# A change to a kernel

A Trainium2 kernel in raw Bass. Each change is traced through the code before it is run; then its result is given, and at the end why.

## The inputs

The reference program's inputs, by name, type and shape:

~~~text
x: float32 [64, 32, 128]
ctx_1024: float32 [64, 257, 128]
mask_BxS2_bk0: bool [64, 257]
L0_xattn_w_q: float32 [128, 128]
L0_xattn_w_kv: float32 [128, 256]
L0_xattn_w_proj: float32 [128, 128]
L0_xattn_w_rel: float32 [1, 16]
L0_attn_in_proj_w: float32 [512, 128]
L0_attn_dt_projs_weight: float32 [4, 256]
L0_attn_dt_projs_bias: float32 [4]
L0_attn_x_proj_w: float32 [2052, 256]
L0_attn_A: float32 [4, 128, 2]
L0_attn_D: float32 [4]
L0_attn_norm_B_w: float32 [256]
L0_attn_norm_C_w: float32 [256]
L0_attn_out_proj_w: float32 [128, 256]
L0_ffn_ln_gamma: float32 [128]
L0_ffn_ln_beta: float32 [128]
L0_ffn_mu: float32 [128, 16, 16]
L0_ffn_scale: float32 [1]
L0_ffn_w1: float32 [16, 128, 32]
L0_ffn_b1: float32 [16, 32]
L0_ffn_w2: float32 [16, 32, 128]
L0_ffn_b2: float32 [16, 128]
L1_xattn_Wq: float32 [128, 128]
L1_xattn_bq: float32 [128]
L1_xattn_Wk: float32 [128, 128]
L1_xattn_bk: float32 [128]
L1_xattn_Wv: float32 [128, 128]
L1_xattn_bv: float32 [128]
L1_xattn_Wo: float32 [128, 128]
L1_xattn_bo: float32 [128]
L1_attn_w_q: float32 [16, 64, 128]
L1_attn_w_k: float32 [16, 64, 128]
L1_attn_w_v: float32 [16, 64, 128]
L1_attn_w_o: float32 [1024, 128]
L1_ffn_tile_sigs: float32 [8, 128]
L1_ffn_W: float32 [8, 128, 128]
L1_ffn_b: float32 [8, 128]
~~~

## The kernel

This version passes the check below. Parts that the changes do not touch are left out, as marked.

~~~python
from contextlib import ExitStack
import numpy as np
import concourse.bass as bass
from concourse import mybir
F32 = mybir.dt.float32
U8 = mybir.dt.uint8
ALU = mybir.AluOpType
ACT = mybir.ActivationFunctionType
AX = mybir.AxisListType
P = 128
D = 128
B, N, S = 64, 32, 257
NB = P // N
T = B // NB
# ... lines 15 to 20 left out
    def sb(self, name, shape, dt=F32):
        return self.stack.enter_context(self.nc.sbuf_tensor(name, shape, dt))
# ... lines 23 to 34 left out
def later(n, first=0):
    return not isinstance(n, int) or n > first
def bc(ap, shape):
    return ap.broadcast_to(shape)
# ... lines 39 to 56 left out
def cross_attention_weights(k, d, ident):
    G, HG = 4, 4
    w_kv, pack = k.sb("xa_wkv", [P, 2 * D]), k.sb("xa_pack", [P, 3 * D + B + 5 * G + S + G * HG])
    at = [0]
    def part(n):
# ... lines 62 to 64 left out
        part(n) for n in (B, D, D, HG, HG, G, S, G * HG, HG, NB, P))
    first = [(w_kv[:, :], d["xa_wkv"]), (pack[:, :], d["xa_pack"])]
    return (w_kv, last_t, w_q, w_p, head_mask, q_mask, w_rel, rel, own_head, own_row, own_b, rep), first
def cross_attention(nc, d, weights, xres, ident, mv, rstd, nmr):
    G, HG = 4, 4
# ... lines 70 to 73 left out
    NT = B
    V0 = S
    with ExitStack() as stack:
# ... lines 77 to 109 left out
        q_ready, kcol_ready, kv_mm, kv_ready, s_mm, s_ready = (
            sem(n) for n in ("q_ready", "kcol_ready", "kv_mm", "kv_ready", "s_mm", "s_ready"))
        exp_ready, rinv_ready, prob_ready, plast_ready, pt_mm, pt_ready, pv_mm = (
            sem(n) for n in ("exp_ready", "rinv_ready", "prob_ready", "plast_ready", "pt_mm", "pt_ready", "pv_mm"))
        plt_mm, plt_ready, pvs_ready, out_mm, res_ready, stats_ready, moments_ready, mv_ready = (
            sem(n) for n in ("plt_mm", "plt_ready", "pvs_ready", "out_mm", "res_ready",
                             "stats_ready", "moments_ready", "mv_ready"))
# ... lines 117 to 121 left out
        def ahead(t, j, b, by):
            b += by
            return t + b // NB, (j + b // NB) % 2, b % NB
        def inside(t, b):
            return not isinstance(t, int) or 0 <= NB * t + b < NT
        def pairs(eng, slot):
# ... lines 128 to 131 left out
                for j in range(2):
                    for b in range(NB):
                        slot(i, j, b)
# ... lines 135 to 142 stand in the diff
        def _(sp):
            for r in range(R):
                sp.dma_start(ctx_t[:, r, :], ctx_b[:, r, :]).then_inc(ctx_in[r], 16)
# ... lines 146 to 152 left out
        def _(pe):
            def keys_values(t, j, b):
# ... lines 155 to 166 left out
            def scores(t, j, b):
# ... lines 168 to 172 left out
                if later(n):
                    pe.wait_ge(s_ready, G * n)
# ... lines 175 to 179 left out
            def turn(t, j, b):
                n, r = NB * t + b, ring(j, b)
                pe.wait_ge(prob_ready, n + 1)
                if later(n):
                    pe.wait_ge(pt_ready, n)
                for c in range(C):
                    for g in range(G):
                        last = nc.tensor.transpose(t_ps[:, c, g * P:g * P + P],
                                                   prob[:, r, g, c * P:c * P + P], ident[:, :])
                last.then_inc(pt_mm, 1)
# ... lines 190 to 201 left out
            def turn_last(t, j):
                pe.wait_ge(plast_ready, t + 1)
                pe.sem_inc(pe_past, 1)
                cols = p_last[:, j, :, :, :, :].rearrange("p u b g h -> p (u b g h)")
                for m in range(4):
                    last = nc.tensor.matmul(plt_ps[quarters(m), :], cols[:, quarters(m)], rep, start=True, stop=True)
                last.then_inc(plt_mm, 1)
            def project(t, i):
                pe.wait_ge(pvs_ready, HG * t + HG)
                pe.wait_ge(wv_ready, i + 1)
                pe.wait_ge(plt_ready, t + 1)
# ... lines 213 to 223 left out
                last.then_inc(xnt_mm, 1)
            def queries(q):
                pe.wait_ge(xnt_ready, q + 1)
# ... lines 227 to 255 stand in the diff
            last.then_inc(klast_mm, 1)
            keys_values(0, 0, 0)
            pe.wait_ge(id_in, 16)
# ... lines 259 to 262 left out
            keys_values(0, 0, 1)
# ... lines 264 to 270 left out
            scores(0, 0, 0)
            queries(1)
            turn_rows(2)
            keys_values(0, 0, 2)
            scores(0, 0, 1)
            queries(2)
            turn_rows(3)
# ... lines 278 to 283 stand in the diff
        def _(act):
            nc.scalar.preload_act_table(ACT.Sqrt)
            def roots(q):
# ... lines 287 to 295 left out
                if q >= 2:
                    act.wait_ge(qt_mm, q - 1)
                nc.scalar.copy(xn_t[:, q % 2, :], t_ps[:, q % 2, :]).then_inc(xnt_ready, 1)
# ... lines 299 to 310 stand in the diff
                                         accum_out=rsum[:, r, g:g + 1]).then_inc(exp_ready, 1)
            def turn(t, j, b):
                n = NB * t + b
                act.wait_ge(pt_mm, n + 1)
                if later(n, 1):
                    act.wait_ge(pv_mm, n - 1)
                nc.scalar.copy(p_t[:, b % 2, :, :], t_ps[:, :, :]).then_inc(pt_ready, 1)
# ... lines 318 to 326 stand in the diff
            act.wait_ge(klast_mm, 1)
            nc.scalar.copy(kv_last[:, :, :].rearrange("p a b -> p (a b)"), pv_ps[:, 0:2 * B]).then_inc(klast_ready, 1)
# ... lines 329 to 336 left out
            exps(0, 0, 0)
            queries(1)
            rows(2)
            exps(0, 0, 1)
# ... lines 341 to 346 left out
        def _(dve):
# ... lines 348 to 368 left out
            def copy_keys_values(t, j, b):
                n, r = NB * t + b, ring(j, b)
                dve.wait_ge(kv_mm, n + 1)
                if later(n, 7):
                    dve.wait_ge(pv_mm, n - 7)
                nc.vector.tensor_copy(kvs[:, r, :].rearrange("p (a s) -> p a s", a=2)[:, :, 0:SP_],
                                      kv_ps[:, :].rearrange("p (a s) -> p a s", a=2)).then_inc(kv_ready, 1)
            def scores(t, j, b):
                n, r = NB * t + b, ring(j, b)
                if later(n, 3):
                    dve.wait_ge(exp_ready, G * (n - 3))
                dve.wait_ge(s_mm, n + 1)
                dve.sem_inc(dve_past, 1)
                for g in range(G):
                    nc.vector.tensor_tensor_reduce(out=s_sb[:, b, g, :], in0=s_ps[:, g, 0:S], in1=nbias[:, g, :],
                                                   scale=1.0, scalar=3e38, op0=ALU.add, op1=ALU.min,
                                                   accum_out=nmax[:, r, g:g + 1]).then_inc(s_ready, 1)
# ... lines 386 to 399 left out
            def spread_last(t):
                dve.wait_ge(plt_mm, t + 1)
                if later(t):
                    dve.wait_ge(out_mm, t)
                nc.vector.tensor_tensor(pl_blk[:, :, :], plt_ps.rearrange("p (b q) -> p b q", b=NB),
                                        bc(own_b.rearrange("p (b o) -> p b o", o=1), (P, NB, N)), ALU.mult).then_inc(plt_ready, 1)
            def residual(t):
                dve.wait_ge(out_mm, t + 1)
                nc.vector.tensor_tensor(tile_at(xres, t), tile_at(xres, t), out_ps, ALU.add).then_inc(res_ready, 1)
            def output_stats(t):
                dve.wait_ge(res_ready, t + 1)
                dve.sem_inc(dve_past, 1)
                nc.vector.bn_stats(stats[:, :], tile_at(xres, t)).then_inc(stats_ready, 1)
            def output_moments(t):
                dve.wait_ge(stats_ready, t + 1)
                if later(t):
                    dve.wait_ge(mv_ready, t)
                dve.sem_inc(dve_past, 1)
                nc.vector.bn_aggr(moments[:, :], stats[:, :]).then_inc(moments_ready, 1)
            def keep_moments(t):
                dve.wait_ge(moments_ready, t + 1)
                nc.vector.tensor_copy(tile_at(mv, t), moments[:, :]).then_inc(mv_ready, 1)
# ... lines 422 to 445 stand in the diff
            dve.wait_ge(w_in, W_IN)
            for g in range(G):
                nc.vector.tensor_scalar(nbias[:, g, :], rel, w_rel[:, g:g + 1], None, ALU.mult).then_inc(nbias_ready, 1)
            input_stats(2)
            copy_keys_values(0, 0, 0)
            normalise(1)
            input_stats(3)
            copy_keys_values(0, 0, 1)
            dve.wait_ge(nbias_ready, G)
            scores(0, 0, 0)
            normalise(2)
            copy_keys_values(0, 0, 2)
# ... lines 458 to 465 stand in the diff
            keep_moments(T - 1)
        @block.gpsimd
        def _(pool):
            def scale(t, j, b):
                n, r = NB * t + b, ring(j, b)
                pool.wait_ge(rinv_ready, n + 1)
                nc.gpsimd.tensor_tensor(prob[:, r, :, :], prob[:, r, :, :],
                                        bc(rinv[:, r, :].rearrange("p (g o) -> p g o", o=1), (P, G, S)),
                                        ALU.mult).then_inc(prob_ready, 1)
            def last_column(t, j):
# ... lines 476 to 479 left out
                nc.gpsimd.tensor_tensor(p_last[:, j, j, :, :, :], bc(prob[:, NB * j:NB * j + NB, :, SP_:S], (P, NB, G, HG)),
                                        bc(own_row.rearrange("p (o u h) -> p o u h", o=1, u=1), (P, NB, G, HG)),
# ... lines 482 to 487 left out
            def queries(t, j):
                nc.gpsimd.tensor_tensor(q_blk[:, NB * j:NB * j + NB, :, :],
                                        bc(tile_at(q_all, t).rearrange("p (b o q) -> p b o q", b=NB, o=1), (P, NB, HG, N)),
                                        bc(q_mask.rearrange("p (o h u) -> p o h u", o=1, u=1), (P, NB, HG, N)),
# ... lines 492 to 496 left out
            def slot(i, j, b):
                t = i * 2 + j
                if inside(t, b + 1):
                    scale(*ahead(t, j, b, 1))
                if b == 0 and j == 1:
                    last_weights(i)
                if b == 2:
                    last_column(t, j)
                if b == 3 and inside(t + 2, 0):
                    last_keys(t + 2, j)
                    queries(t + 2, j)
            pool.wait_ge(w_in, W_IN)
# ... lines 509 to 511 left out
            nc.gpsimd.tensor_tensor(v_last_x[:, :, :], bc(kv_last[:, 1, :].rearrange("p (b o) -> p b o", o=1), (P, B, G * HG)),
                                    bc(own_head.rearrange("p (o h) -> p o h", o=1), (P, B, G * HG)), ALU.mult).then_inc(vlx_ready, 1)
# ... lines 514 to 522 left out
def state_space_weights(k, d):
    H = 4
    w_in, w_x, w_out = k.sb("ss_win", [P, 4 * P]), k.sb("ss_wx", [P, 2, 2, 2, H, P]), k.sb("ss_wout", [P, 2, D])
    w_dt = k.sb("ss_wdt", [P, 2, 2 * H])
    dt_bias = k.sb("ss_dtb", [P, H])
    a_in, nb, ncw, d_col = k.sb("ss_a", [P, H, 2]), k.sb("ss_nb", [P, 2]), k.sb("ss_nc", [P, 2]), k.sb("ss_d", [P, 2])
    loads = [(w_in[:, :], d["ss_win"]), (w_x[:, :, :, :, :, :], d["ss_wx"]), (w_out[:, :, :], d["ss_wout"]),
             (w_dt[:, :, 0:H], d["ss_wdt"]), (w_dt[:, :, H:2 * H], d["ss_ind"]),
             (dt_bias[:, :], d["ss_dtb"].broadcast_to((P, H))), (a_in[:, :, :], d["ss_a"]),
             (nb[:, :], d["ss_nb"]), (ncw[:, :], d["ss_nc"]), (d_col[:, :], d["ss_d"])]
    return (w_in, w_x, w_out, w_dt, dt_bias, a_in, nb, ncw, d_col), loads
def state_space(nc, d, weights, xres, ident, mv, rstd, nmr):
    H, SUB, Q = 4, 2, 512
    CH = 2
    CT = T // CH
# ... lines 538 to 544 stand in the diff
        sem = lambda name: k.sem("ss_" + name)
        (w_in, w_x, w_out, w_dt, dt_bias, a_in, nb, ncw, d_col), w_ld, W_LD = weights
        a_sq, a_abs, a_m2r, a_2i = k.sb("ss_asq", [P, H, 2]), k.sb("ss_aabs", [P, H]), k.sb("ss_am2r", [P, H]), k.sb("ss_a2i", [P, H])
        ones, eps6, one = k.sb("ss_ones", [P, P]), k.sb("ss_eps", [P, 1]), k.sb("ss_one", [P, 1])
        xs, sz = k.sb("ss_xs", [P, 2, CN]), k.sb("ss_sz", [P, 2, CN])
        a_r, a_i = k.sb("ss_ar", [P, H, CN]), k.sb("ss_ai", [P, 2, H, CN])
        w, v, c_pl = k.sb("ss_w", [P, 2, H, CN]), k.sb("ss_v", [P, 2, H, CN]), k.sb("ss_c", [P, 2, H, CN])
# ... lines 552 to 558 stand in the diff
        def part(n):
            at[0] += n
            return room[:, at[0] - n:at[0]]
        xn = [part(P) for _ in range(2)]
        xnt = part(CN)
        m_b, d_b, r_b = ([part(Q) for _ in range(2)] for _ in range(3))
        dg_t, dg_s = ([part(Q).rearrange("p (t n) -> p t n", t=TS) for _ in range(2)] for _ in range(2))
        ss_b = [part(Q) for _ in range(SUB)]
        bank = [k.ps(f"ss_bank{i}", [P, Q]) for i in range(8)]
# ... lines 568 to 582 stand in the diff
        block = stack.enter_context(nc.Block())
        def span(s):
            return slice(s * Q, s * Q + Q)
        def steps(plane):
            dims = "r h" if len(plane.shape) == 4 else "h"
            return plane.rearrange(f"p {dims} (b l) -> p {dims} b l", l=N)
        @block.tensor
        def _(pe):
            pe.wait_ge(set_ready, 7)
            with pe.Fori(0, CH) as c:
# ... lines 593 to 596 left out
                for s in range(SUB):
                    pe.wait_ge(xnt_ready, SUB * c + s + 1)
                    for j in range(4):
# ... lines 600 to 602 left out
                        nc.tensor.matmul(bank[2 + n % 4][:, :], w_in[:, j * P:j * P + P], xnt[:, span(s)],
# ... lines 604 to 645 left out
                for s in range(SUB):
                    pe.wait_ge(ssb_ready, SUB * c + s + 1)
# ... lines 648 to 650 left out
                for u in range(U):
# ... lines 652 to 654 left out
                    if u >= 4:
                        pe.wait_ge(w_ready, U * c + u - 3)
# ... lines 657 to 659 left out
                    last.then_inc(sbc_mm, 1)
                def c_square_sums(u):
                    s, h = units[u]
                    for r in range(2):
                        pe.wait_ge(c_ready, 4 * (U * c + u) + 2 * r + 1)
                        last = nc.tensor.matmul(bank[4 + 2 * s + h // 2][64 * (h % 2):64 * (h % 2) + 64, :], ones[:, 0:64],
                                                sq[:, r, :], start=(r == 0), stop=(r == 1))
                    last.then_inc(ssc_mm, 1)
                pe.wait_ge(w_ready, U * (c + 1))
                pe.wait_ge(a_i_ready, U * (c + 1))
                for u, (s, h) in enumerate(units):
                    if u >= 2:
                        pe.wait_ge(c_ready, 4 * (U * c + u - 1))
                    for r in range(2):
                        for kb in range(2):
                            last = nc.tensor.matmul(bank[2 * (u % 2) + r][:, :], w_x[:, kb, 1, r, h, :], xs[:, kb, span(s)],
                                                    start=(kb == 0), stop=(kb == 1))
                        last.then_inc(c_mm, 1)
                    if u >= 1:
                        c_square_sums(u - 1)
                c_square_sums(U - 1)
# ... lines 681 to 690 stand in the diff
                        last.then_inc(y_mm, 1)
                for s in range(SUB):
                    pe.wait_ge(y_ready, 2 * SUB * c + 2 * s + 2)
                    pe.wait_ge(rc_ready, 4 * (c + 1))
# ... lines 695 to 698 left out
                    last.then_inc(o_mm, 1)
        @block.scalar
        def _(act):
# ... lines 702 to 705 left out
            with act.Fori(0, CH) as c:
                nc.scalar.preload_act_table(ACT.Silu)
                act.wait_ge(chunk_done, c + 1)
                for s in range(SUB):
                    act.wait_ge(xnt_mm, CT * c + TS * s + TS)
                    nc.scalar.copy(xnt[:, span(s)], bank[s][:, :]).then_inc(xnt_ready, 1)
                for s in range(SUB):
                    for j in range(4):
                        act.wait_ge(in_mm, U * c + 4 * s + j + 1)
                        nc.scalar.activation((xs if j < 2 else sz)[:, j % 2, span(s)], bank[2 + j][:, :],
# ... lines 716 to 733 left out
                for u, (s, h) in enumerate(units):
# ... lines 735 to 742 left out
                    else:
                        for sub in range(SUB):
                            act.wait_ge(ssb_mm, U * c + H * sub + H)
# ... lines 746 to 750 left out
                    if u >= 1:
                        s1, h1 = units[u - 1]
                        act.wait_ge(a_i_ready, U * c + u)
                        nc.scalar.mul(a_i[:, 0, h1, span(s1)], a_i[:, 1, h1, span(s1)], -1.0).then_inc(a_n_ready, 1)
                for s in range(SUB):
                    act.wait_ge(sst_mm, SUB * c + s + 1)
# ... lines 757 to 761 left out
                nc.scalar.mul(a_i[:, 0, H - 1, span(SUB - 1)], a_i[:, 1, H - 1, span(SUB - 1)], -1.0).then_inc(a_n_ready, 1)
                act.wait_ge(sc_ready, c + 1)
                for u in range(1, U, 2):
                    s, h = units[u]
                    if u >= 2:
                        act.wait_ge(sbc_mm, U * c + u - 1)
# ... lines 768 to 770 left out
                act.wait_ge(sbc_mm, U * (c + 1))
                act.wait_ge(a_r_ready, U * (c + 1))
                for u, (s, h) in enumerate(units):
                    j = u % 2
                    for r in range(2):
                        act.wait_ge(c_mm, 2 * (U * c + u) + r + 1)
                        if u >= 1:
                            act.wait_ge(ssc_mm, U * c + u)
                        nc.scalar.activation(sq[:, r, :], bank[2 * j + r][:, :], ACT.Square).then_inc(c_ready, 1)
                        nc.scalar.activation(c_pl[:, r, h, span(s)], bank[2 * j + r][:, :], ACT.Copy,
                                             scale=ncw[:, r:r + 1]).then_inc(c_ready, 1)
                for q in range(4):
                    act.wait_ge(ssc_mm, U * c + 2 * q + 2)
                    nc.scalar.activation(rc[:, q, :], bank[4 + q][:, :], ACT.Ln, bias=eps6[:, :], scale=1.0 / (2 * P)).then_inc(rc_ready, 1)
                act.wait_ge(rc_ready, 4 * (c + 1))
                for q in range(4):
                    last = nc.scalar.activation(rc[:, q, :], rc[:, q, :], ACT.Exp, scale=-0.5)
                last.then_inc(yr_ready, 1)
            nc.scalar.preload_act_table(ACT.Sqrt)
        @block.vector
        def _(dve):
# ... lines 792 to 804 left out
            with dve.Fori(0, CH) as c:
# ... lines 806 to 816 left out
                nc.vector.tensor_copy(tx[:, :, :], small[:, :, H:2 * H]).then_inc(x1_ready, 1)
# ... lines 818 to 827 left out
                def decay(u):
# ... lines 829 to 832 left out
                    nc.vector.scalar_tensor_tensor(r_b[j], d_b[j], 2.0, r_b[j], ALU.subtract, ALU.mult, reverse0=True).then_inc(r_ready, 1)
                    dve.wait_ge(r_ready, U * c + u + 1)
                    nc.vector.scalar_tensor_tensor(a_r[:, h, span(s)], m_b[j], 1.0, r_b[j], ALU.subtract, ALU.mult, reverse0=True).then_inc(a_r_ready, 1)
                    nc.vector.scalar_tensor_tensor(a_i[:, 1, h, span(s)], bank[6 + j][:, :], a_2i[:, h:h + 1], r_b[j],
# ... lines 837 to 841 left out
                dve.wait_ge(rbx_ready, c + 1)
                nc.vector.tensor_tensor(sc[:, :, :], tx[:, :, :], rb[:, :, :], ALU.mult).then_inc(sc_ready, 1)
# ... lines 844 to 855 stand in the diff
                                            bc(bank[u % 4][:, :].rearrange("p (o n) -> p o n", o=1), (P, 2, Q)), ALU.mult).then_inc(w_ready, 1)
                    if u >= 1:
                        next_sum(u - 1)
                next_sum(U - 1)
                dve.wait_ge(a_n_ready, U * (c + 1))
                dve.wait_ge(v_ready, 4 * VH * (c + 1))
                half = [slice(0, CB // 2), slice(CB // 2, CB)]
                chain = (va, vb)
                ws, vs, ar_s, ai_s = steps(w[:, :, :, :]), steps(v[:, :, :, :]), steps(a_r[:, :, :]), steps(a_i[:, :, :, :])
                def col(ap, q, at):
                    ap = ap[:, :, 0:VH, half[q], at] if len(ap.shape) == 5 else ap[:, 0:VH, half[q], at]
                    return ap if isinstance(at, int) else ap.squeeze(len(ap.shape) - 1)
                def step(l, g_plane, g_at, at):
                    base = 4 * N * c + 4 * l
                    for q in range(2):
                        if g_plane is vs:
                            dve.wait_ge(chain[q], base)
                        g = col(g_plane, q, g_at)
                        nc.vector.tensor_tensor(t1v[:, q], bc(col(ar_s, q, at).unsqueeze(1), (P, 2, VH, CB // 2)),
                                                g, ALU.mult).then_inc(chain[q], 1)
                        nc.vector.tensor_tensor(t2v[:, q], col(ai_s, q, at), g[:, ::-1], ALU.mult).then_inc(chain[q], 1)
                    for q in range(2):
                        dve.wait_ge(chain[q], base + 1)
                        nc.vector.tensor_tensor(col(vs, q, at), col(vs, q, at), t1v[:, q], ALU.add).then_inc(chain[q], 1)
                    for q in range(2):
                        dve.wait_ge(chain[q], base + 3)
                        nc.vector.tensor_tensor(col(vs, q, at), col(vs, q, at), t2v[:, q], ALU.add).then_inc(chain[q], 1)
                step(0, ws, 0, 0)
# ... lines 884 to 906 stand in the diff
                    for pair in range(2):
                        q = 2 * s + pair
                        dve.wait_ge(y_mm, U * c + 2 * q + 2)
                        nc.vector.tensor_tensor(rc[:, q, :], bank[q][:, :], rc[:, q, :], ALU.mult).then_inc(yr_done, 1)
                    for pair in range(2):
                        q = 2 * s + pair
                        dve.wait_ge(yr_done, 4 * c + q + 1)
                        nc.vector.scalar_tensor_tensor(xs[:, pair, span(s)], rc[:, q, :], d_col[:, pair:pair + 1],
                                                       sz[:, pair, span(s)], ALU.add, ALU.mult).then_inc(y_ready, 1)
                for s in range(SUB):
                    dve.wait_ge(o_mm, SUB * c + s + 1)
                    rows = xres[:, bass.ds(c * CT + s * TS, TS), :]
                    nc.vector.tensor_tensor(rows, rows, bank[4 + s][:, :].rearrange("p (t n) -> p t n", t=TS), ALU.add).then_inc(res_ready, 1)
                for i in range(CT):
                    dve.wait_ge(res_ready, SUB * c + i // TS + 1)
                    dve.sem_inc(dve_past, 1)
                    nc.vector.bn_stats(stats[:, i, :], tile_at(xres, c * CT + i)).then_inc(stats_ready, 1)
                for i in range(CT):
                    dve.wait_ge(stats_ready, CT * c + i + 1)
                    dve.sem_inc(dve_past, 1)
                    nc.vector.bn_aggr(moments[:, i, :], stats[:, i, :]).then_inc(moments_ready, 1)
                dve.wait_ge(moments_ready, CT * (c + 1))
                nc.vector.tensor_copy(mv[:, bass.ds(c * CT, CT), :], moments[:, :, :]).then_inc(chunk_done, 1)
        @block.gpsimd
        def _(pool):
            pool.wait_ge(w_ld, W_LD)
            with pool.Fori(0, CH) as c:
                pool.wait_ge(chunk_done, c + 1)
                def diagonals(dst, src, u, done, mm):
# ... lines 936 to 938 left out
                    nc.gpsimd.tensor_tensor(dst[u % 2], bc(ident[:, :].rearrange("p (o n) -> p o n", o=1), (P, TS, P)),
                                            bc(src[:, TS * s:TS * s + TS, h:h + 1], (P, TS, P)), ALU.mult).then_inc(done, 1)
# ... lines 941 to 943 left out
                for q in range(4):
                    s, pair = q // 2, q % 2
                    if q == 0:
                        pool.wait_ge(in_ready, U * (c + 1))
                    nc.gpsimd.tensor_tensor(sz[:, pair, span(s)], sz[:, pair, span(s)], xs[:, pair, span(s)], ALU.mult).then_inc(sz_ready, 1)
# ... lines 949 to 980 stand in the diff
             (beta[:, :], d["mo_beta"].broadcast_to((P, D))), (scale[:, :], d["mo_scale"].broadcast_to((P, 1)))]
    return (mu, gamma, beta, scale), loads
def expert_layers_weights(k, d):
    E, HID, G, C = 16, 32, 4, 2
# ... lines 985 to 998 left out
def expert_scores(nc, weights, joining, joined, xres, ident, mv, rstd, nmr, x1, disp, comb_t, ones):
    C, SLOTS = 2, 256
    with ExitStack() as stack:
# ... lines 1002 to 1028 left out
        HG = 4
        m_mm, m_ready, w_mm, w_ready = (sem(n) for n in ("m_mm", "m_ready", "w_mm", "w_ready"))
# ... lines 1031 to 1033 left out
        def _(pe):
# ... lines 1035 to 1038 left out
            for q in range(4):
# ... lines 1040 to 1045 left out
                if q >= 2:
                    pe.wait_ge(w_ready, q - 1)
# ... lines 1048 to 1067 left out
            def turn(t, j):
# ... lines 1069 to 1082 left out
            pe.wait_ge(w_ready, 4)
# ... lines 1084 to 1086 left out
            def slot(t, j):
                if not isinstance(t, int) or t + 2 < T:
                    turn_x(t + 2, j)
                turn(t, j)
                if not isinstance(t, int) or t + 2 < T:
                    logits(t + 2, j)
            slots(pe, slot)
        @block.scalar
        def _(act):
# ... lines 1096 to 1120 left out
            def exps(t, j):
                act.wait_ge(mx_ready, t + 1)
                if later(t, 1):
                    act.wait_ge(ct_mm, t - 1)
                nc.scalar.activation(comb[:, j, :], l_ps[:, j, 0:SLOTS], ACT.Exp, bias=mx[:, j:j + 1],
                                     accum_out=sm[:, j:j + 1]).then_inc(exp_ready, 1)
                act.wait_ge(sub_ready, t + 1)
                nc.scalar.activation(disp_t[:, j, :], disp_t[:, j, :], ACT.Exp).then_inc(expt_ready, 1)
# ... lines 1129 to 1138 left out
            def slot(t, j):
                if not isinstance(t, int) or t + 2 < T:
                    xut(t + 2, j)
                if not isinstance(t, int) or t + 1 < T:
                    exps(t + 1, 1 - j)
                out(t, j)
            slots(act, slot)
        @block.vector
        def _(dve):
# ... lines 1148 to 1164 left out
            for q in range(4):
                four = x1[:, 4 * q:4 * q + 4, :]
                dve.wait_ge(x1_ready, q + 1)
                nc.vector.tensor_tensor(four, four, bc(gamma[:, :].unsqueeze(1), (P, 4, D)), ALU.mult).then_inc(xg_ready, 1)
            for q in range(4):
                four = x1[:, 4 * q:4 * q + 4, :]
                dve.wait_ge(xg_ready, q + 1)
                nc.vector.tensor_tensor(four, four, bc(beta[:, :].unsqueeze(1), (P, 4, D)), ALU.add).then_inc(xn_ready, 1)
# ... lines 1173 to 1178 left out
            for q in range(4):
                dve.wait_ge(w_mm, q + 1)
                nc.vector.tensor_copy(w_vo[:, :, q, :], lt_ps[:, q % 2, :].rearrange("p (h c) -> p h c", h=HG)).then_inc(w_ready, 1)
# ... lines 1182 to 1192 left out
            def maxima(t, j):
# ... lines 1194 to 1203 left out
                nc.vector.tensor_tensor(disp_t[:, j, :].rearrange("p (e n) -> p e n", n=N), lt,
                                        bc(mxt[:, j, :].unsqueeze(2), (P, C * NB, N)), ALU.subtract).then_inc(sub_ready, 1)
            def scales(t, j):
# ... lines 1207 to 1211 left out
                part = disp_t[:, j, :].rearrange("p (e n) -> p e n", n=N)
                nc.vector.tensor_reduce(smt[:, j, :], part, AX.X, ALU.add).then_inc(smt_ready, 1)
# ... lines 1214 to 1222 left out
            def slot(t, j):
                if not isinstance(t, int) or t + 1 < T:
                    maxima(t + 1, 1 - j)
                if not isinstance(t, int) or t + 3 < T:
                    unit(t + 3, 1 - j)
                if not isinstance(t, int) or t + 1 < T:
                    scales(t + 1, 1 - j)
            slots(dve, slot)
        @block.gpsimd
        def _(pool):
            for t in range(T):
                nc.gpsimd.memset(disp[:, t, :], 0.0).then_inc(zero_ready, 1)
            def slot(t, j):
                pool.wait_ge(rst_ready, t + 1)
                part = disp_t[:, j, :].rearrange("p (e n) -> p e n", n=N)
                nc.gpsimd.tensor_tensor(part, part, bc(rst[:, j, :].unsqueeze(2), (P, C * NB, N)), ALU.mult).then_inc(dt_ready, 1)
            slots(pool, slot)
def slots(eng, slot, last=4):
# ... lines 1241 to 1247 left out
def expert_layers(nc, d, weights, ctx, xres, mv, xn, disp, comb_t):
    E, SL, HID, C = 16, 16, 32, 2
    G, EG = 4, 4
    with ExitStack() as stack:
# ... lines 1252 to 1262 left out
        (zero_ready, xs_ready, cs_ready, in_mm, in_ready, h_mm, pre_ready, h_ready, so_mm, so_ready, out_mm,
         res_ready, st_ready, mo_ready, past_v, past_g) = (sem(n) for n in (
# ... lines 1265 to 1273 left out
        def _(pe):
# ... lines 1275 to 1290 left out
            def combine(t, j):
                pe.wait_ge(so_ready, 2 * t + 2)
                pe.wait_ge(cs_ready, t + 1)
                if later(t):
                    pe.wait_ge(res_ready, t)
# ... lines 1296 to 1303 left out
            def second(t):
                for q in range(2):
                    pe.wait_ge(h_ready, EG * (t + 1))
# ... lines 1307 to 1314 left out
            def slot(t, j):
                hidden(t)
                if not isinstance(t, int) or t + 1 < T:
                    gather(t + 1, 1 - j)
                if later(t):
                    combine(t - 1, 1 - j)
                second(t)
# ... lines 1322 to 1327 left out
        def _(act):
# ... lines 1329 to 1334 left out
            def hidden(t):
# ... lines 1336 to 1338 left out
                for e in range(EG):
                    rows = slice(HID * e, HID * e + HID)
                    nc.scalar.activation(h_blk[rows, :, :, e, :], pre[rows, :, :, :], ACT.Gelu).then_inc(h_ready, 1)
# ... lines 1342 to 1350 left out
        def _(dve):
# ... lines 1352 to 1356 left out
            def bias(t):
                dve.wait_ge(h_mm, t + 1)
                if later(t):
                    dve.wait_ge(h_ready, EG * t)
# ... lines 1361 to 1369 left out
            def residual(t):
                dve.wait_ge(out_mm, t + 1)
                nc.vector.tensor_tensor(tile_at(xres, t), tile_at(xres, t), out_ps[:, 0:D], ALU.add).then_inc(res_ready, 1)
                statistics(nc, dve, t, xres, mv, stats, moments, res_ready, st_ready, mo_ready, past_v)
# ... lines 1374 to 1376 left out
            def slot(t, j):
                bias(t)
                if not isinstance(t, int) or t + 2 < T:
                    stage(t + 2, j)
                if later(t):
                    residual(t - 1)
                slots_out(t)
# ... lines 1384 to 1422 left out
def masked_attention(nc, d, weights, xres, ident, mv, rstd, nmr):
    KEYS, C = S - 1, (S - 1) // P
    NORM = -float(D) ** -0.5
    TP, U = 2, T // 2
    with ExitStack() as stack:
# ... lines 1428 to 1456 left out
        def steps(eng, slot, last=2):
            slot(0, 0)
            slot(1, 1)
            with eng.Fori(1, (U - last) // 2) as i:
                for j in range(2):
                    slot(i * 2 + j, j)
            for u in range(U - last, U):
                slot(u, u % 2)
# ... lines 1465 to 1478 left out
        def _(pe):
# ... lines 1480 to 1497 left out
            def scores(u, j):
                pe.wait_ge(qk_ready, u + 1)
                pe.wait_ge(ctxt_in[j], nth(u, j) * (LD // 2))
                for i in range(TP):
                    if later(u):
                        pe.wait_ge(skeep_ready, TP * (u - 1) + i + 1)
                    for b in range(NB):
                        last = nc.tensor.matmul(s_ps[N * b:N * b + N, i, 0:S], qk_t[:, i, N * b:N * b + N],
                                                ctx_t[:, j, i * NB + b, :], start=True, stop=True)
                    last.then_inc(s_mm, 1)
# ... lines 1508 to 1516 left out
            def turn_last(u, j):
                pe.wait_ge(plast_ready, u + 1)
                if later(u):
                    pe.wait_ge(plt_ready, u)
                if later(u, 1):
                    pe.wait_ge(res_ready, u - 1)
                for i in range(TP):
                    last = nc.tensor.transpose(l_ps[0:NB, i * P:i * P + P], p_last[:, j, i, :], ident[:, :])
                last.then_inc(plt_mm, 1)
# ... lines 1526 to 1583 left out
        def _(act):
# ... lines 1585 to 1599 left out
            def exps(u, j):
                if later(u, 1):
                    act.wait_ge(pt_mm, u - 1)
                    act.wait_ge(plast_ready, u - 1)
                    act.wait_ge(rinv_ready, u - 1)
                for i in range(TP):
                    act.wait_ge(sall_ready, TP * u + i + 1)
                    nc.scalar.activation(prob[:, j, i, :], s_all[:, j, i, :], ACT.Exp, bias=smin[:, j, i:i + 1], scale=-1.0,
                                         accum_out=rsum[:, j, i:i + 1]).then_inc(exp_ready, 1)
# ... lines 1609 to 1623 left out
            def slot(u, j):
                last_rows(u)
                if more(u):
                    queries(u + 2)
                    query_keys(u + 2)
                turn_c(u)
                values(u)
                if not isinstance(u, int) or u + 3 < U:
                    xnt(u + 3)
                if more(u):
                    exps(u + 2, j)
# ... lines 1635 to 1649 left out
        def _(dve):
# ... lines 1651 to 1657 left out
            def scores(u, j):
# ... lines 1659 to 1697 left out
            def residual(u):
                dve.wait_ge(out_mm, u + 1)
                nc.vector.tensor_tensor(xres[:, bass.ds(u * TP, TP), :], x_bo[:, bass.ds(u * TP, TP), :],
                                        l_ps[:, 0:TP * D].rearrange("p (i c) -> p i c", i=TP), ALU.add).then_inc(res_ready, 1)
# ... lines 1702 to 1744 left out
            def slot(u, j):
                last_column(u, j)
                if more(u):
                    masks_of(u + 2, j)
# ... lines 1749 to 1770 left out
def causal_attention(nc, d, weights, xres, ident, mv, rstd, nmr):
    H, G, HG = 16, 4, 4
    with ExitStack() as stack:
# ... lines 1774 to 1792 left out
        def _(pe):
# ... lines 1794 to 1812 left out
            def scores(t, j):
                pe.wait_ge(z_ready, G * t + G)
                if later(t):
                    pe.wait_ge(masked_ready, t)
                for b in range(NB):
                    last = nc.tensor.matmul(s_ps[N * b:N * b + N, :], xn_t[:, j, N * b:N * b + N], z[:, j, :, N * b:N * b + N],
                                            start=True, stop=True)
                last.then_inc(s_mm, 1)
# ... lines 1821 to 1861 left out
        def _(act):
# ... lines 1863 to 1875 left out
            def exps(t, j):
                act.wait_ge(sub_ready, t + 1)
                if later(t, 1):
                    act.wait_ge(pt_mm, t - 1)
                nc.scalar.activation(prob[:, j, :, :], s_sb[:, :, :], ACT.Exp).then_inc(exp_ready, 1)
# ... lines 1881 to 1885 left out
            def slot(t, j):
                exps(t, j)
                if not isinstance(t, int) or t + 1 < T:
                    turn_x(t + 1, 1 - j)
                    for g in range(G):
                        sources(t + 1, 1 - j, g)
                turn_p(t)
# ... lines 1893 to 1898 left out
        def _(dve):
# ... lines 1900 to 1904 left out
            def scores(t):
# ... lines 1906 to 1928 left out
            def residual(t):
                dve.wait_ge(out_mm, t + 1)
                nc.vector.tensor_tensor(tile_at(xres, t), tile_at(xres, t), o_ps[:, 0:D], ALU.add).then_inc(res_ready, 1)
                statistics(nc, dve, t, xres, mv, stats, moments, res_ready, st_ready, mo_ready, past_v)
# ... lines 1933 to 1956 left out
def routed_linear(nc, d, weights, xres, ident, mv, rstd, nmr):
    E, HALF = 8, 4
    STEPS = HALF + 1
    with ExitStack() as stack:
# ... lines 1961 to 1968 left out
        part = k.sb("rl_part", [P, 2, HALF + 1, D])
# ... lines 1970 to 2038 left out
            def slot(t, j):
                if not isinstance(t, int) or t + 2 < T:
                    stage(t + 2, j)
                parts(t, j)
# ... lines 2043 to 2086 left out
            def slot(t, j):
                add(t, j)
                if later(t):
                    finish(t - 1, 1 - j)
# ... lines 2091 to 2219 left out
~~~

## The check

Each version is built for the chip and then run in the instruction-level simulator with its race detector on. The run must end, and the outputs must be finite and agree with the reference within bounds. A version can fail by a data race, a semaphore race, a deadlock, NaN or inf, wrong values, a read of memory that it has not written, or a refusal by the build. The simulator fills memory that was never written with NaN and refuses most reads of bytes that still belong to an earlier tile.

## Change 1, to the kernel above

~~~diff
--- before.py
+++ after.py
@@ -135,8 +135,8 @@
             for j in range(2):
                 for b in range(NB):
                     slot(T // 2 - 1, j, b)
-            slot(T // 2, 0, 0)
-            slot(T // 2, 0, 1)
+            for b in range(3):
+                slot(T // 2, 0, b)
         def quarters(i):
             return slice(N * i, N * i + N)
         @block.sync
@@ -227,29 +227,30 @@
                 if q:
                     pe.wait_ge(qt_ready, q)
                 nc.tensor.matmul(pv_ps[:, :], w_q, xn_t[:, q % 2, :], start=True, stop=True).then_inc(qt_mm, 1)
+            def banks_read(t, b):
+                pe.wait_ge(s_ready, G * (NB * t + b + 4) if inside(t, b + 3) else G * NT)
             def slot(i, j, b):
                 t = i * 2 + j
-                n = NB * t + b
-                if inside(t, b + 4):
-                    keys_values(*ahead(t, j, b, 4))
+                if inside(t, b):
+                    turn(t, j, b)
                 if inside(t, b - 1):
                     values(*ahead(t, j, b, -1))
-                if b == 1 and later(t):
-                    pe.wait_ge(s_ready, G * n + 3 * G if inside(t, b + 2) else G * NT)
+                if inside(t, b + 5):
+                    keys_values(*ahead(t, j, b, 5))
+                if b == 0 and later(t):
+                    banks_read(t, b)
+                    if later(t, 1):
+                        pe.wait_ge(res_ready, t - 1)
+                    turn_last(t - 1, 1 - j)
+                if b == 2 and later(t):
+                    banks_read(t, b)
                     project(t - 1, i if j else i - 1)
-                if b == 3 and inside(t, b):
-                    pe.wait_ge(s_ready, G * n + 3 * G if inside(t, b + 2) else G * NT)
-                    if later(t):
+                if inside(t, b + 4):
+                    if b == 1 and later(t):
+                        pe.wait_ge(plt_ready, t)
+                    if b == 3 and later(t):
                         pe.wait_ge(res_ready, t)
-                    turn_last(t, j)
-                if inside(t, b):
-                    turn(t, j, b)
-                if inside(t, b + 3):
-                    if b == 0 and later(t):
-                        pe.wait_ge(plt_ready, t)
-                    if b == 2 and later(t):
-                        pe.wait_ge(res_ready, t)
-                    scores(*ahead(t, j, b, 3))
+                    scores(*ahead(t, j, b, 4))
             pe.wait_ge(w_in, W_IN)
             for i in range(2):
                 last = nc.tensor.matmul(pv_ps[:, i * B:i * B + B], w_kv[:, i * D:i * D + D], last_t, start=True, stop=True)
@@ -278,6 +279,8 @@
             keys_values(0, 0, 3)
             scores(0, 0, 2)
             queries(3)
+            keys_values(1, 1, 0)
+            scores(0, 0, 3)
             pe.wait_ge(qt_ready, NQ)
             pairs(pe, slot)
         @block.scalar
@@ -299,12 +302,12 @@
             def queries(q):
                 act.wait_ge(qt_mm, q + 1)
                 nc.scalar.copy(q_all[:, QT * q:QT * q + QT, :].rearrange("p t n -> p (t n)"), pv_ps[:, :]).then_inc(qt_ready, 1)
-            def exps(t, j, b):
+            def exps(t, j, b, groups=range(G)):
                 n, r = NB * t + b, ring(j, b)
                 if later(n, 7):
                     act.wait_ge(pt_mm, n - 7)
                     act.wait_ge(prob_ready, n - 7)
-                for g in range(G):
+                for g in groups:
                     act.wait_ge(s_ready, G * n + g + 1)
                     nc.scalar.activation(prob[:, r, g, :], s_sb[:, b, g, :], ACT.Exp,
                                          bias=nmax[:, r, g:g + 1], scale=-1.0,
@@ -318,9 +321,11 @@
             def slot(i, j, b):
                 t = i * 2 + j
                 if inside(t, b + 2):
-                    exps(*ahead(t, j, b, 2))
+                    exps(*ahead(t, j, b, 2), range(G // 2))
                 if inside(t, b):
                     turn(t, j, b)
+                if inside(t, b + 2):
+                    exps(*ahead(t, j, b, 2), range(G // 2, G))
             act.wait_ge(eps_set, 1)
             roots(0)
             roots(1)
@@ -422,24 +427,24 @@
             def slot(i, j, b):
                 t = i * 2 + j
                 before = later(t)
-                if inside(t, b + 4):
-                    copy_keys_values(*ahead(t, j, b, 4))
                 if inside(t, b + 1):
                     inverse(*ahead(t, j, b, 1))
                 if b == 0 and before:
                     gather_values(t - 1)
+                if inside(t, b + 5):
+                    copy_keys_values(*ahead(t, j, b, 5))
+                if b == 0 and later(t, 1):
+                    output_moments(t - 2)
+                if inside(t, b + 4):
+                    scores(*ahead(t, j, b, 4))
+                if b == 0 and before:
+                    spread_last(t - 1)
+                if b == 1 and later(t, 1):
+                    keep_moments(t - 2)
+                if b == 2 and before:
+                    residual(t - 1)
                 if b == 3 and before:
-                    output_moments(t - 1)
-                if inside(t, b + 3):
-                    scores(*ahead(t, j, b, 3))
-                if b == 1 and before:
-                    residual(t - 1)
-                if b == 2 and before:
                     output_stats(t - 1)
-                if b == 3:
-                    spread_last(t)
-                if b == 3 and before:
-                    keep_moments(t - 1)
             input_stats(0)
             input_stats(1)
             normalise(0)
@@ -458,8 +463,10 @@
             scores(0, 0, 1)
             normalise(3)
             copy_keys_values(0, 0, 3)
+            scores(0, 0, 2)
             inverse(0, 0, 0)
-            scores(0, 0, 2)
+            copy_keys_values(1, 1, 0)
+            scores(0, 0, 3)
             pairs(dve, slot)
             output_stats(T - 1)
             output_moments(T - 1)
@@ -538,7 +545,7 @@
     CB, CN = B // CH, B * N // CH
     TS = CT // SUB
     U = SUB * H
-    VH = H - 1
+    VH = H
     units = [(s, h) for s in range(SUB) for h in range(H)]
     with ExitStack() as stack:
         k = Scope(nc, stack)
@@ -552,7 +559,6 @@
         sq, rc = k.sb("ss_sq", [P, 2, Q]), k.sb("ss_rc", [P, 4, Q])
         x1, dta, dt, tau, tx, rb, sc = (k.sb("ss_" + n, [P, CT, H]) for n in ("x1", "dta", "dt", "tau", "tx", "rb", "sc"))
         t1v, t2v = k.sb("ss_t1v", [P, 2, 2, VH, CB // 2]), k.sb("ss_t2v", [P, 2, 2, VH, CB // 2])
-        t1p, t2p = k.sb("ss_t1p", [P, 2, CB]), k.sb("ss_t2p", [P, 2, CB])
         stats, moments = k.sb("ss_stats", [P, CT, 6]), k.sb("ss_moments", [P, CT, 2])
         room = c_pl[:, :, :, :].rearrange("p r h n -> p (r h n)")
         at = [0]
@@ -568,15 +574,15 @@
         (a_sq_ready, a_sum_ready, set_ready, chunk_done, xn_ready, xnt_mm, xnt_ready, in_mm, in_ready,
          small_mm, x1_ready, soft_ready, dt_ready, tau_ready, dgt_ready, tau_mm, m_ready, d1_ready, r0_ready,
          rt_ready, r_ready, a_r_ready, a_i_ready, a_n_ready, b_mm, b_ready, ssb_mm, ssb_ready, sst_mm, rb_ready, rbx_ready,
-         sc_ready, sbc_mm, w_ready, v_ready, c_mm, c_ready, ssc_mm, rc_ready, sz_ready, va, vb, gp, pv_ready, h_ready,
-         hp_ready, prod_ready, prodp_ready, y_mm, yr_ready, yr_done, y_ready, o_mm, res_ready, stats_ready, moments_ready,
+         sc_ready, sbc_mm, w_ready, v_ready, c_mm, c_ready, ssc_mm, rc_ready, sz_ready, va, vb, h_ready,
+         prod_ready, y_mm, yr_ready, yr_done, y_ready, o_mm, res_ready, stats_ready, moments_ready,
          dve_past) = (sem(n) for n in (
             "a_sq_ready", "a_sum_ready", "set_ready", "chunk_done", "xn_ready", "xnt_mm",
             "xnt_ready", "in_mm", "in_ready", "small_mm", "x1_ready", "soft_ready", "dt_ready", "tau_ready", "dgt_ready",
             "tau_mm", "m_ready", "d1_ready", "r0_ready", "rt_ready", "r_ready", "a_r_ready", "a_i_ready",
             "a_n_ready", "b_mm", "b_ready", "ssb_mm", "ssb_ready", "sst_mm", "rb_ready", "rbx_ready", "sc_ready",
-            "sbc_mm", "w_ready", "v_ready", "c_mm", "c_ready", "ssc_mm", "rc_ready", "sz_ready", "va", "vb", "gp",
-            "pv_ready", "h_ready", "hp_ready", "prod_ready", "prodp_ready", "y_mm", "yr_ready", "yr_done", "y_ready", "o_mm",
+            "sbc_mm", "w_ready", "v_ready", "c_mm", "c_ready", "ssc_mm", "rc_ready", "sz_ready", "va", "vb",
+            "h_ready", "prod_ready", "y_mm", "yr_ready", "yr_done", "y_ready", "o_mm",
             "res_ready", "stats_ready", "moments_ready", "dve_past"))
         dgs_ready = sem("dgs_ready_even"), sem("dgs_ready_odd")
         norm = NormScales(k, "ss", mv, rstd, nmr)
@@ -681,10 +687,7 @@
                 pe.wait_ge(c_ready, 4 * U * (c + 1))
                 for s in range(SUB):
                     for h in range(H):
-                        if h < VH:
-                            pe.wait_ge(prod_ready, SUB * VH * c + VH * s + h + 1)
-                        else:
-                            pe.wait_ge(prodp_ready, SUB * c + s + 1)
+                        pe.wait_ge(prod_ready, U * c + VH * s + h + 1)
                         for r in range(2):
                             last = nc.tensor.matmul(bank[2 * s + h // 2][64 * (h % 2):64 * (h % 2) + 64, :], ones[:, 0:64],
                                                     c_pl[:, r, h, span(s)], start=(r == 0), stop=(r == 1))
@@ -844,12 +847,11 @@
                 decay(U - 1)
                 def next_sum(u):
                     s, h = units[u]
-                    if h < VH:
-                        dve.wait_ge(w_ready, U * c + u + 1)
-                        bs = slice(s * (CB // 2), (s + 1) * (CB // 2))
-                        ws, vs = steps(w[:, :, :, :])[:, :, h, bs, :], steps(v[:, :, :, :])[:, :, h, bs, :]
-                        nc.vector.tensor_tensor(vs[:, :, :, 0:N - 1], ws[:, :, :, 0:N - 1], ws[:, :, :, 1:N], ALU.add).then_inc(v_ready, 1)
-                        nc.vector.tensor_copy(vs[:, :, :, N - 1], ws[:, :, :, N - 1]).then_inc(v_ready, 1)
+                    dve.wait_ge(w_ready, U * c + u + 1)
+                    bs = slice(s * (CB // 2), (s + 1) * (CB // 2))
+                    ws, vs = steps(w[:, :, :, :])[:, :, h, bs, :], steps(v[:, :, :, :])[:, :, h, bs, :]
+                    nc.vector.tensor_tensor(vs[:, :, :, 0:N - 1], ws[:, :, :, 0:N - 1], ws[:, :, :, 1:N], ALU.add).then_inc(v_ready, 1)
+                    nc.vector.tensor_copy(vs[:, :, :, N - 1], ws[:, :, :, N - 1]).then_inc(v_ready, 1)
                 for u, (s, h) in enumerate(units):
                     dve.wait_ge(sbc_mm, U * c + u + 1)
                     nc.vector.tensor_tensor(w[:, :, h, span(s)], w[:, :, h, span(s)],
@@ -884,23 +886,18 @@
                 for l in range(1, N):
                     step(l, vs, l - 1, l)
                 for u, (s, h) in enumerate(units):
-                    if h < VH:
-                        if u == 0:
-                            for q in range(2):
-                                dve.wait_ge(chain[q], 4 * N * (c + 1))
-                        bs = slice(s * (CB // 2), (s + 1) * (CB // 2))
-                        wu, vu = ws[:, :, h, bs, :], vs[:, :, h, bs, :]
-                        nc.vector.tensor_tensor(vu[:, :, :, 0:N - 1], vu[:, :, :, 0:N - 1], wu[:, :, :, 1:N], ALU.subtract).then_inc(h_ready, 1)
+                    if u == 0:
+                        for q in range(2):
+                            dve.wait_ge(chain[q], 4 * N * (c + 1))
+                    bs = slice(s * (CB // 2), (s + 1) * (CB // 2))
+                    wu, vu = ws[:, :, h, bs, :], vs[:, :, h, bs, :]
+                    nc.vector.tensor_tensor(vu[:, :, :, 0:N - 1], vu[:, :, :, 0:N - 1], wu[:, :, :, 1:N], ALU.subtract).then_inc(h_ready, 1)
                 n = 0
                 dve.wait_ge(c_ready, 4 * U * (c + 1))
                 for u, (s, h) in enumerate(units):
-                    if h < VH:
-                        n += 1
-                        dve.wait_ge(h_ready, SUB * VH * c + n)
-                        nc.vector.tensor_tensor(c_pl[:, :, h, span(s)], c_pl[:, :, h, span(s)], v[:, :, h, span(s)], ALU.mult).then_inc(prod_ready, 1)
-                for s in range(SUB):
-                    dve.wait_ge(hp_ready, SUB * c + s + 1)
-                    nc.vector.tensor_tensor(c_pl[:, :, VH, span(s)], c_pl[:, :, VH, span(s)], v[:, :, VH, span(s)], ALU.mult).then_inc(prodp_ready, 1)
+                    n += 1
+                    dve.wait_ge(h_ready, SUB * VH * c + n)
+                    nc.vector.tensor_tensor(c_pl[:, :, h, span(s)], c_pl[:, :, h, span(s)], v[:, :, h, span(s)], ALU.mult).then_inc(prod_ready, 1)
                 dve.wait_ge(yr_ready, c + 1)
                 dve.wait_ge(sz_ready, 4 * (c + 1))
                 for s in range(SUB):
@@ -949,32 +946,6 @@
                 pool.wait_ge(sc_ready, c + 1)
                 for u in range(0, U, 2):
                     diagonals(dg_s, sc, u, dgs_ready[0], sbc_mm)
-                ws, vs, ar_s, ai_s = (steps(x) for x in (w[:, :, :, :], v[:, :, :, :], a_r[:, :, :], a_i[:, :, :, :]))
-                wh, vh, arh, aih = ws[:, :, VH, :, :], vs[:, :, VH, :, :], ar_s[:, VH, :, :], ai_s[:, :, VH, :, :]
-                part = [slice(s * (CB // 2), (s + 1) * (CB // 2)) for s in range(SUB)]
-                for s in range(SUB):
-                    pool.wait_ge(w_ready, U * c + H * s + H)
-                    vp, wp = vh[:, :, part[s], :], wh[:, :, part[s], :]
-                    nc.gpsimd.tensor_tensor(vp[:, :, :, 0:N - 1], wp[:, :, :, 0:N - 1], wp[:, :, :, 1:N], ALU.add).then_inc(pv_ready, 1)
-                    nc.gpsimd.tensor_copy(vp[:, :, :, N - 1], wp[:, :, :, N - 1]).then_inc(pv_ready, 1)
-                pool.wait_ge(a_n_ready, U * (c + 1))
-                pool.wait_ge(pv_ready, 4 * (c + 1))
-                def step(l, g):
-                    base, at = 4 * N * c + 4 * l, vh[:, :, :, l]
-                    if l > 0:
-                        pool.wait_ge(gp, base)
-                    nc.gpsimd.tensor_tensor(t1p[:, :, :], bc(arh[:, :, l].unsqueeze(1), (P, 2, CB)), g, ALU.mult).then_inc(gp, 1)
-                    nc.gpsimd.tensor_tensor(t2p[:, :, :], aih[:, :, :, l], g[:, ::-1], ALU.mult).then_inc(gp, 1)
-                    pool.wait_ge(gp, base + 1)
-                    nc.gpsimd.tensor_tensor(at, at, t1p[:, :, :], ALU.add).then_inc(gp, 1)
-                    pool.wait_ge(gp, base + 3)
-                    nc.gpsimd.tensor_tensor(at, at, t2p[:, :, :], ALU.add).then_inc(gp, 1)
-                for l in range(N):
-                    step(l, vh[:, :, :, l - 1] if l else wh[:, :, :, 0])
-                pool.wait_ge(gp, 4 * N * (c + 1))
-                for s in range(SUB):
-                    vp, wp = vh[:, :, part[s], :], wh[:, :, part[s], :]
-                    nc.gpsimd.tensor_tensor(vp[:, :, :, 0:N - 1], vp[:, :, :, 0:N - 1], wp[:, :, :, 1:N], ALU.subtract).then_inc(hp_ready, 1)
 def expert_scores_weights(k, d):
     mu, gamma, beta, scale = k.sb("mo_mu", [P, 256]), k.sb("mo_gamma", [P, D]), k.sb("mo_beta", [P, D]), k.sb("mo_scale", [P, 1])
     loads = [(mu[:, :], d["mo_mu"]), (gamma[:, :], d["mo_gamma"].broadcast_to((P, D))),
~~~

### Trace

1. The hunks, in order.
- Shared `pairs` tail: calls `slot(T // 2, 0, b)` for b = 0, 1, 2 instead of 0, 1.
- PE `slot` of cross attention: keys run 5 ahead and scores 4 ahead. `turn_last(t - 1)` moves to b == 0 and `project(t - 1)` to b == 2, with a new helper `banks_read`. It touches `s_ps`, `plt_ps`, `out_ps`, `kv_ps`, `s_ready`, `plt_ready`, `res_ready`.
- PE preamble: adds `keys_values(1, 1, 0)` and `scores(0, 0, 3)`.
- ACT `exps`: split in halves around `turn`.
- DVE `slot`: reordered. Its preamble gains `scores(0, 0, 3)` and `copy_keys_values(1, 1, 0)`.
- State space: `VH = H`. The Pool scan with `t1p`, `t2p`, `gp`, `pv_ready`, `hp_ready`, `prodp_ready` is removed, and DVE takes all four heads.

2. Constants: NB = 128 // 32 = 4, T = 64 // 4 = 16, NT = 64, G = 4. With n = 4t + b, valid n is 0 to 63. The tail now runs t = 16, j = 0, with n = 64, 65, 66.

3. Does `banks_read` cover every score read before `turn_last` writes? At slot n the last scores issued are n + 3, by the previous slot. The wait is `G * (NB * t + b + 4)`, four per score set through n + 3. At t = 1, b = 0, that is 32, sets 0 to 7. At t = 16 `inside(16, 3)` is false, so the wait is 256, all that DVE produces. The count is exact.

4. Can PE scores write while DVE reads `plt_ps`, if the two share a bank (the layout is left out)? At b == 0 PE issues `turn_last(t - 1)` and then scores n + 4. DVE runs `scores` n + 4 first, which waits `s_mm`, and then `spread_last(t - 1)`. PE's next scores, at b == 1, wait `plt_ready, t`. The same pattern holds for `out_ps`: `residual(t - 1)` follows DVE `scores` at b == 2, and PE scores at b == 3 wait `res_ready, t`. At t = 15, b == 3 no scores are issued, so `turn_last(15)` has its own `res_ready, t - 1`, that is 15, from `residual(14)`. Both orders hold.

5. Rings with the longer lead. `copy_keys_values` for m = n + 5 waits `pv_mm, m - 7` = n - 2, so values through n - 3 are finished. Index m - 8 = n - 3 is exactly the slot overwritten. DVE `scores` for m waits `exp_ready, G * (m - 3)`, so exps through m - 4 are finished, and `s_sb[:, b]` repeats every 4. Both close. `ahead` at b = 3 with +5 gives b = 8, hence t + 2, the same j, b = 0: correct.

6. Is there a cycle in the steady state? DVE slot n needs `inverse` n + 1, which needs exps n + 1 in full. Their second half is in ACT slot n - 1, after `turn` n - 1, which needs PE `turn` n - 1. That needs `prob_ready` n, from Pool slot n - 2 and DVE `inverse` n - 1 in DVE slot n - 2. The chain goes to smaller slots. `gather_values(t - 1)` needs values n - 1, early in PE slot n and ahead of `turn_last`. `spread_last` needs `out_mm, t - 1`, from PE slot (t - 1, 2). `project(t - 1)` needs `plt_ready` t, from DVE slot (t, 0). No cycle appears.

7. Pool feeds with the longer lead. Scores of t + 2, b = 0 now start in PE slot (t + 1, 0). Pool writes `last_keys(t + 2, j)` and `queries(t + 2, j)` in its slot (t, 3), after `scale` n + 1, whose `rinv_ready` comes from DVE slot (t, 3). That is still a slot earlier.

8. DVE tail. At t = 16: b = 0 does `gather_values(15)`, `output_moments(14)`, `spread_last(15)`; b = 1 does `keep_moments(14)`; b = 2 does `residual(15)`. Then the printed calls for T - 1 follow. `output_stats(14)` ran at (15, 3), so `stats_ready` 15 is present. `residual(15)` is why b = 2 was added. PE at b = 2 does `project(15, 7)`, likewise needed. ACT calls are all under `inside`, so they vanish at n = 64 to 66.

9. The same tail on Pool. Its `slot(i, j, b)` has the parameters `pairs` supplies; the calling line lies in the left-out 514 to 522. At t = 16, b = 2: `inside(t, b + 1)` is false, so there is no `scale`. Further down stands `if b == 2:` followed by `last_column(t, j)`, with no `inside`. The old tail stopped at b = 1 and never reached it. The new one calls `last_column(16, 0)`.

10. What does `last_column(16, 0)` need? It reads `prob[:, NB * j:NB * j + NB, :, SP_:S]`, written in place by `scale` on Pool. In a normal slot (t, 2), `scale` of 4t + 3 has just been issued, so a wait for the four sets of t is `prob_ready` at 4t + 4. Lines 476 to 479, which hold any waits, are left out. The Trainium skill's GPSIMD page says completion of one Pool instruction does not hold back the next, and that a wait is needed when another core's partitions are read; these reads stay in their own partitions, so that page alone does not force one. This kernel does wait on its own engine for such reads: the removed Pool scan has `pool.wait_ge(gp, base + 1)`, and DVE has `dve.wait_ge(res_ready, t + 1)`. A `prob_ready` wait is therefore very likely.

11. With that wait: t = 16 asks for 4 * 16 + 4 = 68. `scale` runs for n = 0 to 63 only, each adding one, so `prob_ready` ends at 64. Pool waits for ever. A trip at t = 15 asks for 64 and is met, so all earlier work proceeds and the stop is at the tail. Without the wait the call would only rewrite ring half 0 of `p_last` and raise `plast_ready` to 17, after its last use by `turn_last(14)`.

12. State space, counts: U = 8, CB = 32, N = 32. `next_sum` gives 2 per unit, 16 per chunk, matching `4 * VH * (c + 1)`. `h_ready` gives 8 per chunk and is awaited at `SUB * VH * c + n`. `prod_ready` is awaited at `U * c + VH * s + h + 1`, in unit order s then h, up to 8(c + 1). Each half of `chain` gets four per step, as before.

13. State space, data: head 3 of `v` is now written by `next_sum` on DVE before `dve.wait_ge(v_ready, ...)`. `col` takes `0:VH`, now all four heads, and `a_n_ready, U * (c + 1)` covers the negated `a_i`. `t1v` becomes 2 * 2 * 4 * 16 floats, 1 KiB, and `t1p`, `t2p` go, so space does not grow. No printed line still names a removed semaphore.

14. Weighing: the banks, rings and state-space counts close. The open fault is the unguarded `last_column(16, 0)` on Pool, reached through the lengthened tail. Its likely wait for 68 `prob_ready` increments has only 64 coming, on every schedule. The forecast is a hang at the end of cross attention; the left-out wait lines leave some doubt.

Verdict before the run: it deadlocks (chance of passing: 13 in 100).

### Result

The version deadlocked.

~~~text
DeadlockException: Deadlock detected!
simulate(): machine quiescent with 5 timeline(s) still parked — deadlock:
  The program has branches, so an instruction said to be still to come may never run.
  Core 0: PL is stuck at I-2734 (EventSemaphore, just before kernel.py:487): xa_prob_ready (Sem143) is 64 and must be >= 68. Everything found on this core that adds to it has run; PL I-2727 (TensorTensor, kernel.py:479) is the last in program order.
  Core 0: DVE is stuck at I-2746 (EventSemaphore, just after kernel.py:426): barrier_Pool_Activation_PE_DVE_SP_release (Sem97) is 0 and must be >= 1. PL I-2751 (EventSemaphore, just before kernel.py:2095) would add 4, but comes 5 instructions after I-2734, where PL is stuck; 12 more instructions would add to it.
  Core 0: SP is stuck at I-2748 (EventSemaphore): barrier_Pool_Activation_PE_DVE_SP_release (Sem97) is 0 and must be >= 1. PL I-2751 (EventSemaphore, just before kernel.py:2095) would add 4, but comes 5 instructions after I-2734, where PL is stuck; 12 more instructions would add to it.
  Core 0: ACT is stuck at I-2742 (EventSemaphore, just after kernel.py:350): barrier_Pool_Activation_PE_DVE_SP_release (Sem97) is 0 and must be >= 1. PL I-2751 (EventSemaphore, just before kernel.py:2095) would add 4, but comes 5 instructions after I-2734, where PL is stuck; 12 more instructions would add to it.
  ... the rest is left out
~~~

## Trying a fix

Steps 9 to 11 found this. PL parks on xa_prob_ready, 64 against 68, in `last_column(16, 0)`; its last producer, PL I-2727, has run. The other printed engines only await the barrier; the fifth is cut off. The `b == 2` call needs the guard `inside(t, b)`.

~~~diff
--- before.py
+++ after.py
@@ -508,5 +508,5 @@
                 if b == 0 and j == 1:
                     last_weights(i)
-                if b == 2:
+                if b == 2 and inside(t, b):
                     last_column(t, j)
                 if b == 3 and inside(t + 2, 0):
~~~

At t = 16, b = 2 the guard tests 66 < 64 and Pool skips the call; for t up to 15, and inside the loop, nothing changes. The three printed engines besides Pool already stand at the barrier, so cross attention should now end. The new risk is what the hang hid: the state-space section with `VH = H` runs for the first time. Its counts close in the printed lines, but the left-out ones may hold a race. Chance of passing: 84 in 100.

The patched version passed the check.

The pass confirms that the skipped call was the only obstacle in this check, and that the state-space part of change 1 runs clean in it; the patched version was not run on a chip. The guard cures the fault. It adds no wait and gives up nothing, since no tile 16 exists. `if b == 0 and j == 1:` before `last_weights(i)` is equally bare, and the tail does not reach it while it keeps j = 0; the body of `last_weights` is left out, so what a call there would do is not shown.

## Why change 1 failed

A wait for a count above all the increments that will ever be made cannot end; the hang page of the Trainium skill lists an unsatisfiable semaphore wait as a cause, and a chip would hang too. The same unguarded `if b == 2:` stood in the passing kernel, where the tail stopped at b = 1 and so never reached it. No chip run is shown.

The trace in hindsight. The forecast was right, for the real cause. Steps 9 and 11 decided it. Step 10 rested on left-out lines for the wait, called "very likely", and step 9 on the left-out Pool call of `pairs`; the message settles both. The counts of step 12 are borne out by the patched version's pass.

One phrase is loose. Step 11 says the call would come "after its last use by `turn_last(14)`". Ring half 0 is indeed last read for t = 14, so the buffer claim holds, but `plast_ready` is last awaited by `turn_last(15)`, at 16.

To carry over. When a shared loop tail is extended by a position, evaluate every engine's slot function at the new index, and check that each branch reached there is either guarded or waits only for semaphore increments that have been made or are still to come.
